# A change to a kernel

A Trainium2 kernel in raw Bass. Each change is traced through the code before it is run; then its result is given, and at the end why.

## The inputs

From the reference program:

~~~python
kernel_name = 'mk_macaron_d2_jaxref_r8_3f34ee'
~~~

The reference program's inputs, by name, type and shape:

~~~text
L0_attn_X: float32 [8, 256, 128]
L0_attn_Wq: float32 [128, 1024]
L0_attn_Wk: float32 [128, 256]
L0_attn_Wv: float32 [128, 256]
L0_attn_Wo: float32 [1024, 128]
L0_ffn_Wg: float32 [128, 8]
L0_ffn_bg: float32 [8]
L0_ffn_W0: float32 [8, 128, 512]
L0_ffn_b0: float32 [8, 512]
L0_ffn_W1: float32 [8, 128, 512]
L0_ffn_b1: float32 [8, 512]
L0_ffn_W2: float32 [8, 512, 128]
L0_ffn_b2: float32 [8, 128]
L1_attn_w: float32 [128]
L1_attn_u: float32 [128]
L1_attn_rk: float32 [128]
L1_attn_rv: float32 [128]
L1_attn_rr: float32 [128]
L1_attn_crk: float32 [128]
L1_attn_crr: float32 [128]
L1_attn_Wk: float32 [128, 128]
L1_attn_Wv: float32 [128, 128]
L1_attn_Wr: float32 [128, 128]
L1_attn_Wck: float32 [512, 128]
L1_attn_Wcv: float32 [128, 512]
L1_attn_Wcr: float32 [128, 128]
L1_attn_ln1_g: float32 [128]
L1_attn_ln1_b: float32 [128]
L1_attn_ln2_g: float32 [128]
L1_attn_ln2_b: float32 [128]
L1_ffn_W1: float32 [8, 128, 512]
L1_ffn_b1: float32 [8, 512]
L1_ffn_W2: float32 [8, 512, 128]
L1_ffn_b2: float32 [8, 128]
L1_ffn_gate_W: float32 [128, 8]
L1_ffn_shared_W: float32 [128, 128]
L1_ffn_shared_b: float32 [128]
L1_ffn_gamma: float32 [128]
L1_ffn_beta: float32 [128]
~~~

## The kernel

This version passes the check below. Parts that the changes do not touch are left out, as marked.

~~~python
import concourse.bass as bass
from concourse import mybir
from contextlib import ExitStack
F32 = mybir.dt.float32
R32 = mybir.dt.float32r
U32 = mybir.dt.uint32
I32 = mybir.dt.int32
ALU = mybir.AluOpType
ACT = mybir.ActivationFunctionType
AX = mybir.AxisListType
P = 128
B, T, D = 8, 256, 128
NT = B * T // P
NBLK = 4
TPB = NT // NBLK
BC = TPB * P
E = 8
HC = 4
EPS = 1e-5
TS = P
NTILE = (2 * NT * P + E * (TS - 1)) // TS
NA = -(-NTILE // 2) * 2
SLOTS_BASE = 2 * NT * P
WSLOTS, XSLOTS, PIECES, LAG = 5, 6, 4, 3
BEHIND = 3
PLACES, PLAG, OUT, HIDS = 7, 7, 4, 12
# ... lines 27 to 45 left out
class Moe:
    def __init__(self, name, gated):
        self.name, self.gated = name, gated
        self.ups = 2 if gated else 1
        self.cols = GLU_COLS if gated else MLP_COLS
        self.places = WSLOTS if gated else PLACES
# ... lines 52 to 55 left out
        self.combine_scale = 0.5 if gated else 1.0
        self.func = ACT.Silu if gated else ACT.Gelu
def turns_of(slots, i):
    return len(range(i, NTILE, slots))
def signals_of_one_use(kind, what):
    if kind in ("glu", "mlp"):
        per = {"_up": HC * NTILE, "_act": HC * NTILE, "_hid": HC * NTILE, "_dn": HC * NTILE, "_gT": NTILE, "_xt": NTILE,
               "_ysb": NTILE, "_yT": NTILE, "_yo": NTILE, "_xn_out": 16 * NBLK, "_logits": 1, "_scattered": 16 * NTILE, "_incl": 1, "_offs": 1,
               "_te": 1, "_pos": 1, "_onehot": PIECES, "_table": 1, "_idx": 1, "_gap": 1, "_tanh": 1}
        places = WSLOTS if kind == "glu" else PLACES
        for i in range(places):
            per[f"_w_in{i}"] = 16 * turns_of(places, i)
        for i in range(XSLOTS):
# ... lines 69 to 78 stand in the diff
    def shared(self, what):
        return self.kind in ("glu", "mlp") and what not in OF_ONE_KIND
    def __add__(self, what):
        return ("moe" if self.shared(what) else self.kind) + what
    def at(self, what, value):
        return value + (self.moe_use if self.shared(what) else self.use) * signals_of_one_use(self.kind, what)
def later(value):
    return not isinstance(value, int) or value > 0
def build_program(nc, x_in, glu_pack, glu_gate, glu_gate_b, mlp_pack, mlp_gate, mlp_shared, mlp_rows,
                  attn_pack, rwkv_pack, rwkv_cols, out, stages=("glu", "attn", "glu", "mlp", "rwkv", "mlp")):
    ctx = ExitStack()
    with ctx:
        def sb(name, shape, dt=F32):
            return ctx.enter_context(nc.sbuf_tensor(name, shape, dt))
        sems = {}
        def sem(name):
            if name not in sems:
                sems[name] = ctx.enter_context(nc.semaphore(name))
            return sems[name]
        x_tok = sb("x_tok", [P, NT, D])
# ... lines 99 to 112 stand in the diff
        xn_tok = sb("xn_tok", [P, 2, TPB, D])
        xn_dram = nc.dram_tensor("xn_rows", [NT * P, D], F32)
        v_rows = nc.dram_tensor("v_rows", [2 * NBLK * 2 * XAW, 256], F32)
        y_dram = nc.dram_tensor("y_rows", [NTILE * TS, D], F32)
        banks = [ctx.enter_context(nc.psum_tensor(f"bank{i}", [P, 512], F32)) for i in range(8)]
# ... lines 118 to 137 left out
        shared_raw = sb("shared_raw", [P, D + 1])
        shared_row = sb("shared_row", [1, TPB * D])
        half_gamma = sb("half_gamma", [P, D])
        half_beta = sb("half_beta", [P, D])
# ... lines 142 to 163 left out
        w_tok = sb("w_tok", [P, 2, NT])
# ... lines 165 to 175 left out
        xm_tok, xT_sb, wt, eq_a, oh_a, oh_b, xg, xt, act_ring, hid, yt, yo, y_in, sh_tok, mix_w, cv_w = shared_place(
# ... lines 177 to 195 left out
        (xa, xb_f, xin, kf, vf, rf, mm, t1, t2, ss, aa, qf, zf, relu, kc, sig, outs) = shared_place(
            ("xa", [P, 2, 2, T + 1], F32), ("xb", [P, 2, 2, T + 1], F32), ("xin", [P, NT, D], F32),
            ("kf", [P, B, T], F32), ("vf", [P, B, T], F32), ("rf", [P, B, T], F32), ("mm", [P, B, T + 1], F32),
            ("t1", [P, B, T], F32), ("t2", [P, B, T], F32), ("ss", [P, B, T + 1], F32), ("aa", [P, B, T + 1], F32),
            ("qf", [P, B, T], F32), ("zf", [P, B, T], F32), ("relu", [P, 2, BC], F32), ("kc", [P, 4, BC], F32), ("sig", [P, 2, BC], F32),
            ("outs", [P, 2, BC], F32))
        order = [(Stage(kind, stages[:n].count(kind), sum(k in ("glu", "mlp") for k in stages[:n])), kind)
                 for n, kind in enumerate(stages)]
        def prepared(n):
            return n > 0 and order[n][1] == "rwkv" and order[n - 1][1] == "mlp"
        def feeds(n):
            return n + 1 < len(order) and prepared(n + 1)
        def x_done(n):
            return sem("x_loaded") if n < 0 else sem(order[n][0] + "_x_done")
# ... lines 210 to 212 left out
        def link(ins):
            chain[0] += 1
            ins.then_inc(sem("dve_chain"), 1)
            nc.vector.wait_ge(sem("dve_chain"), chain[0])
        block = ctx.enter_context(nc.Block())
        def rstd_pool(pool, st, name, n, slot=0):
            pool.wait_ge(sem(st + name + "_var"), st.at(name + "_var", n + 1))
            pool.tensor_tensor(rstd[:, slot, :], var_eps[:, slot, :], neghalf[:, :], ALU.pow).then_inc(
                sem(st + name + "_rstd"), 1)
# ... lines 222 to 225 left out
        def moments(v, st, name, src, slot=0):
            for t in range(TPB):
                ins = nc.vector.bn_stats(stats[:, slot, t, :], src(t))
            link(ins)
            for t in range(TPB):
                ins = nc.vector.bn_aggr(meanvar[:, slot, t, :], stats[:, slot, t, :])
            link(ins)
            nc.vector.tensor_scalar_add(var_eps[:, slot, :], meanvar[:, slot, :, 1], EPS).then_inc(
                sem(st + name + "_var"), 1)
        def normalise(v, st, name, src, n, slot=0, dst=None):
            v.wait_ge(sem(st + name + "_rstd"), st.at(name + "_rstd", n + 1))
            dst = dst or (lambda t: xn_tok[:, slot, t, :])
            for t in range(TPB):
                ins = nc.vector.tensor_scalar(dst(t), src(t), meanvar[:, slot, t, 0:1], rstd[:, slot, t:t + 1],
                                              ALU.subtract, ALU.mult)
            return ins
        def layernorm(v, st, name, src, n, dst=None):
# ... lines 243 to 248 left out
        def tile_weights(sp, n, st, m, j):
# ... lines 250 to 254 left out
            sp.dma_start(weight(m, j, 0, m.cols), pack[:, bass.ds(e * m.cols, m.cols)]).then_inc(
                sem(st + f"_w_in{slot}"), 16)
        def zero_values(sp):
            sp.wait_ge(sem("zero_rows_set"), 1)
            runs = 2 * NBLK * 2
            for first, count in ((0, LEFT), (LEFT + T, XAW - LEFT - T)):
                sp.dma_start(bass.AP(v_rows, first * 256, [[XAW * 256, runs], [256, count], [1, 256]]),
                             zero_rows[0:runs, :].unsqueeze(1).broadcast_to([runs, count, 256])).then_inc(
                    sem("v_zero"), 16)
        def moe_sp(sp, n, st, m):
# ... lines 265 to 278 left out
            sp.wait_ge(sem(st + "_scattered"), st.at("_scattered", 16 * NTILE))
# ... lines 280 to 284 left out
            for b in range(NBLK):
                src = y_dram.ap()[0:2 * NT * P, :].rearrange("(k p t) d -> p k t d", k=2, p=P)[:, :, TPB * b:TPB * (b + 1), :]
                for k in range(2):
                    sp.dma_start(y_in[:, k, TPB * b:TPB * (b + 1), :], src[:, k, :, :]).then_inc(
                        sem(st + f"_y_in{k}{b}"), 16)
        def xg_place(m, j):
            return j if not m.gated else j % XSLOTS
        def gather(pool, n, st, m, j):
            slot = j % XSLOTS
            if j >= XSLOTS and not m.gated:
# ... lines 295 to 301 left out
        def scatter(pool, n, st, m, j):
            pool.wait_ge(sem(st + "_yo"), st.at("_yo", j + 1))
            pool.indirect_dma_start(
                out=y_dram.ap()[0:2 * NT * P, :], out_offset=bass.IndirectOffsetOnAxis(ap=sidx[:, j:j + 1], axis=0),
                in_=yo[:, j, :], in_offset=None, bounds_check=SLOTS_BASE - 1, oob_is_err=False).then_inc(
                sem(st + "_scattered"), 16)
        def attn_weight(i):
            c, rest = divmod(i, 2)
            cols = slice(c * 512, (c + 1) * 512)
            nc.vector.wait_ge(sem("attn_in"), 16)
            if rest:
                nc.vector.wait_ge(sem("attn_w_ready"), i)
                ins = nc.vector.tensor_tensor(al[:, cols], attn_raw[:, cols], ah[:, cols].bitcast(F32), ALU.subtract)
# ... lines 315 to 317 left out
        def moe_pool(pool, n, st, m):
            for b in range(NBLK):
                pool.wait_ge(sem(st + "_in_var"), st.at("_in_var", b + 1))
                pool.tensor_tensor(scale_in[:, b, :], var_eps[:, b % 2, :], neghalf[:, :], ALU.pow).then_inc(
                    sem(st + "_in_rstd"), 1)
            pool.wait_ge(sem(st + "_xn_out"), st.at("_xn_out", 16 * NBLK))
            pool.wait_ge(sem(st + "_idx"), st.at("_idx", 1))
            if not m.gated:
                for j in range(NTILE):
# ... lines 327 to 334 stand in the diff
            for j in range(NTILE):
                if j + XSLOTS < NTILE:
                    gather(pool, n, st, m, j + XSLOTS)
                if j >= BEHIND:
# ... lines 339 to 344 stand in the diff
                act.activation(xT_sb[:, b, :], TRS[b % 2][:, :], ACT.Copy).then_inc(sem(st + "_xT_sb"), 1)
            def norm(b):
                act.wait_ge(sem(st + "_in_shift"), st.at("_in_shift", b + 1))
                for t in range(TPB):
                    ins = act.activation(xm_tok[:, TPB * b + t, :], x_tok[:, TPB * b + t, :], ACT.Identity,
                                         bias=shift_in[:, b, t:t + 1], scale=scale_in[:, b, t:t + 1])
# ... lines 351 to 357 left out
            act.activation(tanh_gap[:, :], gap[:, :], ACT.Tanh, scale=0.5).then_inc(sem(st + "_tanh"), 1)
            if not m.gated:
                for b in range(NBLK):
                    act.wait_ge(sem(st + "_shared"), st.at("_shared", b + 1))
                    act.activation(sh_tok[:, TPB * b:TPB * (b + 1), :],
# ... lines 363 to 368 stand in the diff
                if j >= 2:
                    act.wait_ge(sem(st + "_up"), st.at("_up", HC * (j - 1)))
                act.activation(xt[:, j % 2, :], XT, ACT.Copy).then_inc(sem(st + "_xt"), 1)
            def chunk(j, c):
                k = HC * j + c
# ... lines 374 to 376 left out
                act.activation(act_ring[:, k % 4, :], banks[k % 4][:, 0:TS], m.func,
                               bias=weight(m, j, m.bias_act + c, 1)).then_inc(sem(st + "_act"), 1)
            def tile_out(j):
# ... lines 380 to 382 left out
                act.activation(yt[:, j % 2, :], YD[j % 2], ACT.Identity,
                               bias=weight(m, j, m.bias_out, 1)).then_inc(sem(st + "_ysb"), 1)
# ... lines 385 to 395 left out
        def plain_tiles_act(act, n, st, m):
            def tile_in(j):
# ... lines 398 to 400 left out
                act.activation(xt[:, j % 4, :], turned_in(j), ACT.Copy).then_inc(sem(st + "_xt"), 1)
            def chunk(j, c):
# ... lines 403 to 406 left out
                act.activation(hid[:, k % HIDS, :], banks[j % 3][:, c * TS:(c + 1) * TS], m.func,
                               bias=weight(m, j, m.bias_act + c, 1)).then_inc(sem(st + "_hid"), 1)
            def tile_out(j):
# ... lines 410 to 412 left out
                act.activation(yt[:, j % 3, :], YD[j % 2], ACT.Identity,
                               bias=weight(m, j, m.bias_out, 1)).then_inc(sem(st + "_ysb"), 1)
# ... lines 415 to 424 left out
        def moe_pe(pe, n, st, m):
# ... lines 426 to 440 left out
            if n:
                pe.wait_ge(x_done(n - 1), x_at(n - 1, NBLK))
# ... lines 443 to 457 left out
            def shared(b):
# ... lines 459 to 462 left out
                ins.then_inc(sem(st + "_shared"), 1)
# ... lines 464 to 481 left out
        def gated_tiles_pe(pe, n, st, m):
# ... lines 483 to 488 left out
            def up(j, c):
                k, slot = HC * j + c, j % m.places
                if c == 0:
                    pe.wait_ge(sem(st + "_xt"), st.at("_xt", j + 1))
                    pe.wait_ge(sem(st + f"_w_in{slot}"), st.at(f"_w_in{slot}", 16 * (j // m.places + 1)))
# ... lines 494 to 526 left out
        def plain_tiles_pe(pe, n, st, m):
            def tile_in(j):
                slot = j % XSLOTS
                pe.wait_ge(sem(st + f"_xg_in{slot}"), st.at(f"_xg_in{slot}", 16 * (j // XSLOTS + 1)))
                if j == 2:
                    pe.wait_ge(sem(st + "_shared_act"), st.at("_shared_act", NBLK))
# ... lines 533 to 537 left out
            def up(j, c):
                slot = j % m.places
                if c == 0:
                    pe.wait_ge(sem(st + "_xt"), st.at("_xt", j + 1))
                    pe.wait_ge(sem(st + f"_w_in{slot}"), st.at(f"_w_in{slot}", 16 * (j // m.places + 1)))
                    if j >= 3:
                        pe.wait_ge(sem(st + "_hid"), st.at("_hid", HC * (j - 2)))
                    else:
                        pe.wait_ge(sem(st + "_shared_act"), st.at("_shared_act", j + 1))
# ... lines 547 to 580 left out
        def masks(v):
# ... lines 582 to 598 left out
            nc.vector.tensor_scalar(mask[:, :, :], seen[:, :, :], -1.0, -HIDDEN, ALU.add, ALU.mult).then_inc(
# ... lines 600 to 607 left out
        def moe_dve(v, n, st, m):
            def tokens(b):
                return lambda t: x_tok[:, TPB * b + t, :]
            def enter_moments(b):
                v.wait_ge(x_done(n - 1), x_at(n - 1, b + 1))
                moments(v, st, "_in", tokens(b), b % 2)
            def enter_norm(b):
                v.wait_ge(sem(st + "_in_rstd"), st.at("_in_rstd", b + 1))
                nc.vector.scalar_tensor_tensor(shift_in[:, b, :], meanvar[:, b % 2, :, 0], -1.0, scale_in[:, b, :],
                                               ALU.mult, ALU.mult).then_inc(sem(st + "_in_shift"), 1)
# ... lines 618 to 635 left out
            for k in range(2):
                link(nc.vector.tensor_reduce(top[:, k, :], logits[:, :, :].rearrange(flip), AX.X, ALU.max))
                if k:
                    nc.vector.tensor_tensor(gap[:, :], top[:, 0, :], top[:, 1, :], ALU.subtract).then_inc(
# ... lines 640 to 674 left out
            per = 2 * NT // PIECES
            for i in range(PIECES):
# ... lines 677 to 682 left out
                nc.vector.tensor_tensor(oh_a[:, us, :], eq_a[:, us, :], code[:, us].unsqueeze(2).broadcast_to(hi),
                                        ALU.mult).then_inc(sem(st + "_onehot"), 1)
# ... lines 685 to 690 left out
            link(nc.vector.tensor_scalar(w_tok[:, 1, :], tanh_gap[:, :], -s, s, ALU.mult, ALU.add))
            if not m.gated:
                for b in range(NBLK):
                    tb = slice(TPB * b, TPB * (b + 1))
                    v.wait_ge(sem(st + "_shared_act"), st.at("_shared_act", b + 1))
                    nc.vector.tensor_scalar_mul(sh_tok[:, tb, :], sh_tok[:, tb, :], 0.5)
                    link(nc.vector.tensor_tensor(x_tok[:, tb, :], x_tok[:, tb, :],
                                                 half_beta[:, :].unsqueeze(1).broadcast_to([P, TPB, D]), ALU.add))
            if n == 0:
                constants(v)
            def chunk(j, c):
                k = HC * j + c
                v.wait_ge(sem(st + "_act"), st.at("_act", k + 1))
                if k >= 4:
                    v.wait_ge(sem(st + "_dn"), st.at("_dn", k - 3))
                nc.vector.scalar_tensor_tensor(
                    hid[:, k % 4, :], banks[k % 4][:, TS:2 * TS], weight(m, j, m.bias_lin + c, 1),
                    act_ring[:, k % 4, :], ALU.add, ALU.mult).then_inc(sem(st + "_hid"), 1)
            def tile_out(j):
                v.wait_ge(sem(st + "_yT"), st.at("_yT", j + 1))
                nc.vector.tensor_copy(yo[:, j, :], YO if m.gated else turned_out(j)).then_inc(sem(st + "_yo"), 1)
            late = 2 if m.gated else OUT
            for j in range(NTILE):
                if m.gated:
# ... lines 715 to 718 left out
                if m.gated:
                    chunk(j, 2)
                    chunk(j, 3)
                if n == 0 and 8 <= j < 8 + 2 * OCOL // 512:
                    attn_weight(j - 8)
                if feeds(n) and 8 <= j < 8 + 11:
# ... lines 725 to 761 stand in the diff
        NI = len(ITEMS)
        def evacuated(number, by_dve):
            whole, rest = divmod(number, NI)
            mine = [x[0] == "K" if by_dve else x[0] != "K" for x in ITEMS]
            return whole * sum(mine) + sum(mine[:rest])
# ... lines 767 to 795 left out
        def attn_pool(pool, n, st, m):
            if n:
                pool.wait_ge(x_done(n - 1), x_at(n - 1, NBLK))
# ... lines 799 to 805 left out
            def normal(u):
                pool.wait_ge(sem(st + "_rowinv"), st.at("_rowinv", u + 1))
                pr = probs[0:ROWS, u % 4, :, :]
                pool.tensor_tensor(pr, pr, rowinv[0:ROWS, u % 4, :].unsqueeze(2).broadcast_to([ROWS, 8, KEYS]),
                                   ALU.mult).then_inc(sem(st + "_probs"), 1)
# ... lines 811 to 818 left out
        def attn_act(act, n, st, m):
            def enter(i):
# ... lines 821 to 823 left out
                act.activation(xa_h[:, :], banks[7][:, :], ACT.Copy).then_inc(sem(st + "_xh"), 1)
# ... lines 825 to 851 left out
            def turned(u):
# ... lines 853 to 855 left out
                act.activation(probsT[:, u % 2, :], banks[2 + u % 2][:, 0:4 * ROWS], ACT.Copy).then_inc(
                    sem(st + "_probsT_read"), 1)
            def mixed(u):
                i, q = u // QB, u % QB
                act.wait_ge(sem(st + "_y"), st.at("_y", u + 1))
                if q == 0 and i:
                    act.wait_ge(sem(st + "_wo_T"), st.at("_wo_T", i))
                act.activation(y_sb[:, :, :, q * QW:(q + 1) * QW].rearrange("p s j w -> p (s j) w"),
                               banks[4][:, 0:4 * ROWS].rearrange("p (g w) -> p g w", w=QW), ACT.Copy).then_inc(
                    sem(st + "_y_read"), 1)
            def leave(i):
                act.wait_ge(sem(st + "_wo_T"), st.at("_wo_T", i + 1))
                act.activation(wo_T[:, :], banks[7][:, :], ACT.Copy).then_inc(sem(st + "_wo_T_read"), 1)
# ... lines 869 to 895 left out
        def attn_pe(pe, n, st, m):
            def enter(i):
# ... lines 898 to 900 left out
                if i >= 3:
                    pe.wait_ge(x_done(n), x_at(n, i - 2))
# ... lines 903 to 951 left out
            def mix(u):
                i, q = u // QB, u % QB
                if q % VG == 0:
                    per = 128 if q == 0 else 64
                    pe.wait_ge(sem(st + f"_v_in{i % 2}{q // VG}"), per * (i // 2 + 1))
# ... lines 957 to 965 left out
            def leave(i):
                pe.wait_ge(sem(st + "_y_read"), st.at("_y_read", QB * (i + 1)))
                pe.wait_ge(sem(st + "_xl"), st.at("_xl", min(i + 3, NBLK)))
                if i:
                    pe.wait_ge(x_done(n), x_at(n, i))
# ... lines 971 to 978 left out
            if n:
                pe.wait_ge(x_done(n - 1), x_at(n - 1, NBLK))
# ... lines 981 to 1007 left out
        def attn_dve(v, n, st, m):
            def enter(i):
                v.wait_ge(x_done(n - 1), x_at(n - 1, i + 1))
# ... lines 1011 to 1015 left out
            def low(i):
                v.wait_ge(sem(st + "_xh"), st.at("_xh", i + 1))
                nc.vector.tensor_tensor(xa_l[:, :], banks[7][:, :], xa_h[:, :].bitcast(F32), ALU.subtract).then_inc(
# ... lines 1019 to 1043 left out
            def centre(u):
# ... lines 1045 to 1049 left out
                nc.vector.tensor_tensor(scores[0:ROWS, u % 2, :, :], sc,
                                        rowmax[0:ROWS, u % 2, :].unsqueeze(2).broadcast_to(wide),
                                        ALU.subtract).then_inc(sem(st + "_centred"), 1)
# ... lines 1053 to 1059 left out
            def leave(i):
                v.wait_ge(sem(st + "_wo"), st.at("_wo", i + 1))
                xb = x_tok[:, TPB * i:TPB * (i + 1), :]
                nc.vector.tensor_tensor(xb, xb, banks[7][:, :].rearrange("p (t d) -> p t d", d=D),
                                        ALU.add).then_inc(x_done(n), 1)
# ... lines 1065 to 1096 left out
        def rwkv_weight(i):
            nc.vector.wait_ge(sem("rwkv_in"), 16)
            if i < 10:
                side, j = divmod(i, 5)
                lo, hi = ((KW, VW), (VW, RW), (RW, CKW), (CKW, CRW), (CRW, CVW))[j]
                scale = mix_cols[:, C_RK + j:C_RK + j + 1] if side == 0 else one_minus[:, j:j + 1]
                ins = nc.vector.tensor_scalar_mul(mix_w[:, side, lo:hi], rwkv_in[:, lo:hi], scale)
# ... lines 1104 to 1106 left out
        def rwkv_sp(sp, n, st, m):
            if not prepared(n):
                if n:
                    sp.wait_ge(x_done(n - 1), x_at(n - 1, NBLK))
                rwkv_raw(sp)
        def seqs(b):
            return slice(2 * b, 2 * b + 2)
# ... lines 1114 to 1131 stand in the diff
                pool.tensor_tensor(zf[:, seqs(b), :], vf[:, seqs(b), :], aa[:, seqs(b), 0:T], ALU.subtract)
                pool.tensor_tensor(vf[:, seqs(b), :], vf[:, seqs(b), :], aa[:, seqs(b), 0:T], ALU.add).then_inc(
                    sem(st + "_va"), 1)
            def second_power(b):
                rstd_pool(pool, st, "_ln2", b, 2)
            def outer_residual(b):
# ... lines 1138 to 1151 stand in the diff
                outer_residual(b)
        def rwkv_act(act, n, st, m):
            def enter(b):
                act.wait_ge(sem(st + "_xaT"), st.at("_xaT", b + 1))
                if b >= 2:
                    act.wait_ge(sem(st + "_kvr"), st.at("_kvr", 3 * (b - 1)))
                act.activation(xa[:, b % 2, :, 1:T + 1], two(banks[6][:, :]), ACT.Identity, scale=mix_cols[:, C_G1:C_G1 + 1],
                               bias=mix_cols[:, C_B1:C_B1 + 1]).then_inc(sem(st + "_xa"), 1)
            def take(b, j):
                dst, scale = ((kf, 1.0), (vf, 0.25), (rf, 1.0))[j]
                act.wait_ge(sem(st + "_kvr"), st.at("_kvr", 3 * b + j + 1))
                act.activation(dst[:, seqs(b), :], two(banks[j][:, :]), ACT.Copy, scale=scale).then_inc(
                    sem(st + "_kvr_read"), 1)
            def decays(b, r):
                act.wait_ge(sem(st + "_clip"), st.at("_clip", CLIPS.index((b, r)) + 1))
                act.activation(t1[:, seqs(b), :], t1[:, seqs(b), :], ACT.Exp, scale=-1.0)
# ... lines 1168 to 1171 left out
            def shares(b):
                act.wait_ge(sem(st + "_clip"), st.at("_clip", CLIPS.index((b, 1)) + 1))
                act.activation(qf[:, seqs(b), :], kf[:, seqs(b), :], ACT.Tanh, scale=0.5, bias=half_u[:, :]).then_inc(
                    sem(st + "_q"), 1)
            def gate(b):
                act.wait_ge(sem(st + "_kvr_read"), st.at("_kvr_read", 3 * b + 3))
                act.activation(rf[:, seqs(b), :], rf[:, seqs(b), :], ACT.Tanh, scale=0.5).then_inc(sem(st + "_gate"), 1)
            def second(b):
# ... lines 1180 to 1182 left out
                act.activation(xb_f[:, b % 2, :, 1:T + 1], two(banks[6][:, :]), ACT.Identity,
                               scale=mix_cols[:, C_G2:C_G2 + 1], bias=mix_cols[:, C_B2:C_B2 + 1]).then_inc(
# ... lines 1185 to 1193 left out
            def out_gate(b):
                act.wait_ge(sem(st + "_cr"), st.at("_cr", b + 1))
                if b >= 2:
                    act.wait_ge(sem(st + "_out"), st.at("_out", b - 1))
                act.activation(sig[:, b % 2, :], banks[2][:, :], ACT.Tanh, scale=0.5).then_inc(sem(st + "_sig"), 1)
# ... lines 1199 to 1258 left out
        def rwkv_pe(pe, n, st, m):
# ... lines 1260 to 1271 left out
            def project(b, j):
# ... lines 1273 to 1276 left out
                shifted(banks[j][:, :], slice(c, c + P), xa[:, b % 2, :, :]).then_inc(sem(st + "_kvr"), 1)
# ... lines 1278 to 1290 left out
            def up(b, c):
# ... lines 1292 to 1295 left out
                shifted(banks[3 + k % 2][:, :], slice(CKW + c * P, CKW + (c + 1) * P), xb_f[:, b % 2, :, :]).then_inc(
# ... lines 1297 to 1309 left out
            def down(b, c):
                k = HC * b + c
                pe.wait_ge(sem(st + "_kc"), st.at("_kc", k + 1))
                if c == 0 and b:
                    pe.wait_ge(sem(st + "_out"), st.at("_out", b))
                for t in range(TPB):
                    ins = nc.tensor.matmul(banks[5][:, t * P:(t + 1) * P], kc[:, k % 4, t * P:(t + 1) * P],
# ... lines 1317 to 1323 stand in the diff
            enter(0)
            project(0, 0)
            project(0, 1)
            project(0, 2)
            enter(1)
# ... lines 1329 to 1352 left out
                    second(b + 1)
                down(b, 2)
                down(b, 3)
        CLIPS = [(0, 0), (1, 0), (0, 1), (2, 0), (1, 1), (3, 0), (2, 1), (3, 1)]
        def rwkv_dve(v, n, st, m):
# ... lines 1358 to 1373 stand in the diff
                if b:
# ... lines 1375 to 1381 stand in the diff
                gap = kf[:, seqs(b), :]
                nc.vector.tensor_scalar_max(t1[:, seqs(b), :], gap, 0.0)
                nc.vector.tensor_scalar_min(t2[:, seqs(b), :], gap, 0.0).then_inc(sem(st + "_clip"), 1)
            def peaks(b):
                if b == 0:
                    v.wait_ge(sem(st + "_pad"), st.at("_pad", 5))
                v.wait_ge(sem(st + "_kvr_read"), st.at("_kvr_read", 3 * b + 1))
                for s in range(2 * b, 2 * b + 2):
                    ins = nc.vector.tensor_tensor_scan(mm[:, s, 1:T + 1], kf[:, s, :], w_cols, NEG_INF, ALU.max, ALU.add)
                link(ins)
                link(nc.vector.tensor_tensor(kf[:, seqs(b), :], kf[:, seqs(b), :], mm[:, seqs(b), 0:T], ALU.subtract))
                clips(b)
            def sums(b):
                v.wait_ge(sem(st + "_decay0"), st.at("_decay0", b + 1))
                for s in range(2 * b, 2 * b + 2):
                    ins = nc.vector.tensor_tensor_scan(ss[:, s, 1:T + 1], t1[:, s, :], t2[:, s, :], 1.0, ALU.mult, ALU.add)
                ins.then_inc(sem(st + "_ss"), 1)
            def gaps(b):
                v.wait_ge(sem(st + "_ln_ss"), st.at("_ln_ss", b + 1))
                link(nc.vector.tensor_tensor(kf[:, seqs(b), :], kf[:, seqs(b), :], qf[:, seqs(b), :], ALU.subtract))
                clips(b)
            def mixes(b):
                v.wait_ge(sem(st + "_decay1"), st.at("_decay1", b + 1))
                v.wait_ge(sem(st + "_kvr_read"), st.at("_kvr_read", 3 * b + 2))
                link(nc.vector.tensor_tensor(t2[:, seqs(b), :], t2[:, seqs(b), :], vf[:, seqs(b), :], ALU.mult))
                for s in range(2 * b, 2 * b + 2):
                    ins = nc.vector.tensor_tensor_scan(aa[:, s, 1:T + 1], t1[:, s, :], t2[:, s, :], 0.0, ALU.mult, ALU.add)
                ins.then_inc(sem(st + "_aa"), 1)
            def gated(b):
# ... lines 1411 to 1413 left out
                link(nc.vector.tensor_tensor(z, z, qf[:, seqs(b), :], ALU.mult))
                link(nc.vector.tensor_tensor(z, z, vf[:, seqs(b), :], ALU.add))
                v.wait_ge(sem(st + "_gate"), st.at("_gate", b + 1))
                nc.vector.scalar_tensor_tensor(z, rf[:, seqs(b), :], 1.0, z, ALU.add, ALU.mult).then_inc(sem(st + "_z"), 1)
            def first_sum(b):
                v.wait_ge(sem(st + "_zT"), st.at("_zT", b + 1))
                v.wait_ge(sem(st + "_xin"), st.at("_xin", b + 1))
                x1 = xin[:, TPB * b:TPB * (b + 1), :]
                nc.vector.tensor_tensor(x1, x1, banks[7][:, :].rearrange("p (t d) -> p t d", d=D), ALU.add).then_inc(
                    sem(st + "_x1"), 1)
                v.wait_ge(sem(st + "_x1"), st.at("_x1", b + 1))
                moments(v, st, "_ln2", lambda t: xin[:, TPB * b + t, :], 2)
            def second_norm(b):
                if b:
                    v.wait_ge(sem(st + "_xbT"), st.at("_xbT", b))
                normalise(v, st, "_ln2", lambda t: xin[:, TPB * b + t, :], b, 2,
                          lambda t: xn_tok[:, 1, t, :]).then_inc(sem(st + "_ln2_norm"), 1)
            def leave(b):
                v.wait_ge(sem(st + "_cv"), st.at("_cv", HC * (b + 1)))
                v.wait_ge(sem(st + "_sig"), st.at("_sig", b + 1))
                nc.vector.scalar_tensor_tensor(outs[:, b % 2, :], sig[:, b % 2, :], 1.0, banks[5][:, :], ALU.add,
                                               ALU.mult).then_inc(sem(st + "_out"), 1)
                v.wait_ge(sem(st + "_out"), st.at("_out", b + 1))
                v.wait_ge(sem(st + "_x_x1"), st.at("_x_x1", b + 1))
                xb = x_tok[:, TPB * b:TPB * (b + 1), :]
                nc.vector.tensor_tensor(xb, xb, outs[:, b % 2, :].rearrange("p (t d) -> p t d", d=D), ALU.add).then_inc(
                    x_done(n), 1)
# ... lines 1441 to 1454 stand in the diff
            norm_in(3)
            sums(1)
            mixes(0)
            peaks(2)
            gated(0)
# ... lines 1460 to 1464 left out
            peaks(3)
            gated(1)
# ... lines 1467 to 1472 left out
            gated(2)
# ... lines 1474 to 1477 left out
            gated(3)
# ... lines 1479 to 1483 left out
        GLU, MLP = Moe("glu", True), Moe("mlp", False)
# ... lines 1485 to 1489 left out
        def _(sp):
# ... lines 1491 to 1495 left out
            sp.dma_start(gate_bias[:, :], glu_gate_b.broadcast_to([P, E])).then_inc(sem("first_gate_in"), 16)
            sp.dma_start(gate_raw["mlp"][:, :], mlp_gate).then_inc(sem("small_in"), 16)
            sp.dma_start(shared_raw[:, :], mlp_shared).then_inc(sem("small_in"), 16)
            sp.dma_start(half_gamma[:, :], mlp_rows[0:1, :].broadcast_to([P, D])).then_inc(sem("small_in"), 16)
            sp.dma_start(half_beta[:, :], mlp_rows[1:2, :].broadcast_to([P, D])).then_inc(sem("small_in"), 16)
# ... lines 1501 to 1505 left out
            for b in range(NBLK):
                sp.wait_ge(x_done(len(order) - 1), x_at(len(order) - 1, b + 1))
                sp.dma_start(out.rearrange("b (t p) d -> p (b t) d", p=P)[:, TPB * b:TPB * (b + 1), :],
                             x_tok[:, TPB * b:TPB * (b + 1), :]).then_inc(sem("stored"), 16)
# ... lines 1510 to 1555 left out
def _layout(i):
# ... lines 1557 to 1561 left out
    def pack(ups, down, biases):
        per = []
# ... lines 1564 to 1566 left out
        return np.ascontiguousarray(np.concatenate(per, axis=1))
# ... lines 1568 to 1594 left out
~~~

## The check

Each version is built for the chip and then run in the instruction-level simulator with its race detector on. The run must end, and the outputs must be finite and agree with the reference within bounds. A version can fail by a data race, a semaphore race, a deadlock, NaN or inf, wrong values, a read of memory that it has not written, or a refusal by the build. The simulator fills memory that was never written with NaN and refuses most reads of bytes that still belong to an earlier tile. The race detector takes semaphore waits and drains, with what follows from them, as order. Queue order serves between TensorE's matmuls and transposes, except in the row-tile case below; on another engine it does not order a compute instruction's write after an earlier compute instruction's read, whatever the distance. It also counts as data races, when nothing orders them, two engines on one PSUM bank and 32-partition quadrant, reads included; two matmuls from different row tiles of one tiling mode into one bank and quadrant; and two Pool instructions in which different Q7 cores both read or both write the same 16 partitions, the cores being counted from each operand's start partition. A wait on an engine's compute instruction covers its earlier compute instructions. Most reads of SBUF or PSUM bytes last written under another tensor's name are refused, padding included.

## Change 1, to the kernel above

~~~diff
--- before.py
+++ after.py
@@ -69,10 +69,12 @@
             per[f"_xg_in{i}"] = 16 * turns_of(XSLOTS, i)
         for b in range(NBLK):
             per[f"_y_in0{b}"] = per[f"_y_in1{b}"] = 16
+        per["_y_first"] = per["_y_sum"] = NBLK - 1
         return per.get(what, NBLK)
     return NBLK
-OF_ONE_KIND = ("_act", "_shared", "_shared_act", "_out_var", "_out_rstd") + tuple(f"_w_in{i}" for i in range(PLACES)) + tuple(
-    f"_y_in{k}{b}" for k in range(2) for b in range(NBLK)) + ("_scattered", "_pos")
+OF_ONE_KIND = ("_act", "_shared", "_shared_act", "_out_var", "_out_rstd", "_out_shift", "_out_norm", "_out_gamma") + tuple(
+    f"_w_in{i}" for i in range(PLACES))
+OUT_SLOT, IN_SLOT, SLOTS = 3, 3 + NBLK, 3 + 2 * NBLK
 class Stage:
     def __init__(self, kind, use, moe_use):
         self.kind, self.use, self.moe_use = kind, use, moe_use
@@ -99,14 +101,14 @@
         ident = sb("ident", [P, P])
         one = sb("one", [P, 1])
         neghalf = sb("neghalf", [P, TPB])
-        stats = sb("stats", [P, 3, TPB, 6])
-        meanvar = sb("meanvar", [P, 3, TPB, 2])
-        var_eps = sb("var_eps", [P, 3, TPB])
-        rstd = sb("rstd", [P, 3, TPB])
+        stats = sb("stats", [P, SLOTS, TPB, 6])
+        meanvar = sb("meanvar", [P, SLOTS, TPB, 2])
+        var_eps = sb("var_eps", [P, SLOTS, TPB])
+        rstd = sb("rstd", [P, SLOTS, TPB])
         scale_in = sb("scale_in", [P, NBLK, TPB])
         shift_in = sb("shift_in", [P, NBLK, TPB])
-        var2 = sb("var2", [P, 2, 2, TPB])
-        rstd2 = sb("rstd2", [P, 2, 2, TPB])
+        var2 = sb("var2", [P, NBLK, 2, TPB])
+        rstd2 = sb("rstd2", [P, NBLK, 2, TPB])
         mix_cols = sb("mix_cols", [P, N_COLS])
         one_minus = sb("one_minus", [P, 5])
         half_u = sb("half_u", [P, 1])
@@ -327,8 +329,17 @@
                     gather(pool, n, st, m, j)
                 for j in range(NTILE):
                     scatter(pool, n, st, m, j)
-                for b in range(NBLK):
-                    rstd_pool(pool, st, "_out", b, b % 2)
+                sums_pool(pool, n, st, m)
+                if not feeds(n):
+                    power, gamma = plain_tail_pool(pool, n, st)
+                    power(0)
+                    power(1)
+                    gamma(0)
+                    power(2)
+                    gamma(1)
+                    power(3)
+                    gamma(2)
+                    gamma(3)
                 return
             for j in range(XSLOTS):
                 gather(pool, n, st, m, j)
@@ -339,6 +350,69 @@
                     scatter(pool, n, st, m, j - BEHIND)
             for j in range(NTILE - BEHIND, NTILE):
                 scatter(pool, n, st, m, j)
+            sums_pool(pool, n, st, m)
+        def tail_block(b):
+            return slice(TPB * b, TPB * (b + 1))
+        def sums_pool(pool, n, st, m):
+            onto = x_tok if m.gated else sh_tok
+            for b in range(1, NBLK):
+                tb = tail_block(b)
+                pool.wait_ge(sem(st + "_y_first"), st.at("_y_first", b))
+                pool.tensor_tensor(onto[:, tb, :], onto[:, tb, :], y_in[:, 0, tb, :], ALU.add).then_inc(
+                    sem(st + "_y_sum"), 1)
+        def plain_tail_pool(pool, n, st):
+            def power(b):
+                rstd_pool(pool, st, "_out", b, OUT_SLOT + b)
+            def gamma(b):
+                tb = tail_block(b)
+                pool.wait_ge(sem(st + "_out_norm"), st.at("_out_norm", b + 1))
+                pool.tensor_tensor(sh_tok[:, tb, :], sh_tok[:, tb, :],
+                                   half_gamma[:, :].unsqueeze(1).broadcast_to([P, TPB, D]), ALU.mult).then_inc(
+                    sem(st + "_out_gamma"), 1)
+            return power, gamma
+        def tail_act(act, n, st, m):
+            for b in range(1, NBLK):
+                act.wait_ge(sem(st + f"_y_in0{b}"), st.at(f"_y_in0{b}", 16))
+                for t in range(TPB * b, TPB * (b + 1)):
+                    ins = act.activation(y_in[:, 0, t, :], y_in[:, 0, t, :], ACT.Copy, scale=w_tok[:, 0, t:t + 1])
+                ins.then_inc(sem(st + "_y_first"), 1)
+            if m.gated:
+                return
+            for b in range(NBLK):
+                act.wait_ge(sem(st + "_out_shift"), st.at("_out_shift", b + 1))
+                for t in range(TPB):
+                    at = sh_tok[:, TPB * b + t, :]
+                    ins = act.activation(at, at, ACT.Identity, bias=shift_in[:, b, t:t + 1],
+                                         scale=rstd[:, OUT_SLOT + b, t:t + 1])
+                ins.then_inc(sem(st + "_out_norm"), 1)
+        def mixed(v, n, st, m, b):
+            onto = x_tok if m.gated else sh_tok
+            for k in range(2):
+                if k == 0 and b:
+                    v.wait_ge(sem(st + "_y_sum"), st.at("_y_sum", b))
+                    continue
+                v.wait_ge(sem(st + f"_y_in{k}{b}"), st.at(f"_y_in{k}{b}", 16))
+                for t in range(TPB * b, TPB * (b + 1)):
+                    ins = nc.vector.scalar_tensor_tensor(onto[:, t, :], y_in[:, k, t, :], w_tok[:, k, t:t + 1],
+                                                         onto[:, t, :], ALU.mult, ALU.add)
+                if k == 0:
+                    link(ins)
+            return ins
+        def plain_tail_dve(v, n, st, m):
+            def out_moments(b):
+                link(mixed(v, n, st, m, b))
+                moments(v, st, "_out", lambda t: sh_tok[:, TPB * b + t, :], OUT_SLOT + b)
+            def out_shift(b):
+                v.wait_ge(sem(st + "_out_rstd"), st.at("_out_rstd", b + 1))
+                nc.vector.scalar_tensor_tensor(shift_in[:, b, :], meanvar[:, OUT_SLOT + b, :, 0], -1.0,
+                                               rstd[:, OUT_SLOT + b, :], ALU.mult, ALU.mult).then_inc(
+                    sem(st + "_out_shift"), 1)
+            def out_add(b):
+                tb = tail_block(b)
+                v.wait_ge(sem(st + "_out_gamma"), st.at("_out_gamma", b + 1))
+                nc.vector.tensor_tensor(x_tok[:, tb, :], x_tok[:, tb, :], sh_tok[:, tb, :], ALU.add).then_inc(
+                    x_done(n), 1)
+            return out_moments, out_shift, out_add
         def moe_act(act, n, st, m):
             def enter(b):
                 act.wait_ge(sem(st + "_xT"), st.at("_xT", b + 1))
@@ -363,6 +437,7 @@
                                    banks[b][:, :].rearrange("p (t d) -> p t d", d=D), ACT.Gelu).then_inc(
                         sem(st + "_shared_act"), 1)
             (gated_tiles_act if m.gated else plain_tiles_act)(act, n, st, m)
+            tail_act(act, n, st, m)
         def gated_tiles_act(act, n, st, m):
             def tile_in(j):
                 act.wait_ge(sem(st + "_gT"), st.at("_gT", j + 1))
@@ -725,37 +800,25 @@
                     rwkv_weight(j - 8)
             for j in range(NTILE - late, NTILE):
                 tile_out(j)
-            def mixed(b):
-                for k in range(2):
-                    v.wait_ge(sem(st + f"_y_in{k}{b}"), st.at(f"_y_in{k}{b}", 16))
-                    for t in range(TPB * b, TPB * (b + 1)):
-                        onto = x_tok if m.gated else sh_tok
-                        ins = nc.vector.scalar_tensor_tensor(onto[:, t, :], y_in[:, k, t, :], w_tok[:, k, t:t + 1],
-                                                             onto[:, t, :], ALU.mult, ALU.add)
-                    if k == 0:
-                        link(ins)
-                return ins
             if m.gated:
                 for b in range(NBLK):
-                    mixed(b).then_inc(x_done(n), 1)
+                    mixed(v, n, st, m, b).then_inc(x_done(n), 1)
                 return
-            def out_moments(b):
-                link(mixed(b))
-                moments(v, st, "_out", lambda t: sh_tok[:, TPB * b + t, :], b % 2)
-            def out_norm(b):
-                tb = slice(TPB * b, TPB * (b + 1))
-                spread = [P, TPB, D]
-                link(normalise(v, st, "_out", lambda t: sh_tok[:, TPB * b + t, :], b, b % 2,
-                               lambda t: sh_tok[:, TPB * b + t, :]))
-                link(nc.vector.tensor_tensor(sh_tok[:, tb, :], sh_tok[:, tb, :],
-                                             half_gamma[:, :].unsqueeze(1).broadcast_to(spread), ALU.mult))
-                nc.vector.tensor_tensor(x_tok[:, tb, :], x_tok[:, tb, :], sh_tok[:, tb, :], ALU.add).then_inc(
-                    x_done(n), 1)
+            if feeds(n):
+                return
+            out_moments, out_shift, out_add = plain_tail_dve(v, n, st, m)
             out_moments(0)
-            for b in range(NBLK):
-                if b + 1 < NBLK:
-                    out_moments(b + 1)
-                out_norm(b)
+            out_moments(1)
+            out_shift(0)
+            out_moments(2)
+            out_shift(1)
+            out_add(0)
+            out_moments(3)
+            out_shift(2)
+            out_add(1)
+            out_shift(3)
+            out_add(2)
+            out_add(3)
         def attn_items(i):
             return ((), (), ("V0", "V1"), ("K0", "K1"), ("Q0", "Q1"), ("Q2", "Q3"), ("Q4", "Q5"), ("Q6",), ("Q7",))
         ITEMS = [x for slot in attn_items(0) for x in slot]
@@ -1114,18 +1177,18 @@
         def two(ap):
             return ap.rearrange("p (s t) -> p s t", s=2)
         def rwkv_pool(pool, n, st, m):
-            if n:
+            if n and not prepared(n):
                 pool.wait_ge(x_done(n - 1), x_at(n - 1, NBLK))
             def first_powers(b):
                 pool.wait_ge(sem(st + "_in_var"), st.at("_in_var", b + 1))
-                pool.tensor_tensor(rstd2[:, b % 2, :, :], var2[:, b % 2, :, :],
+                pool.tensor_tensor(rstd2[:, b, :, :], var2[:, b, :, :],
                                    neghalf[:, :].unsqueeze(1).broadcast_to([P, 2, TPB]), ALU.pow).then_inc(
                     sem(st + "_in_rstd"), 1)
             def residual(b):
                 pool.wait_ge(sem(st + "_in_rstd"), st.at("_in_rstd", b + 1))
                 for t in range(TPB):
-                    ins = pool.tensor_scalar(xin[:, TPB * b + t, :], x_tok[:, TPB * b + t, :], meanvar[:, b % 2, t, 0:1],
-                                             rstd2[:, b % 2, 0, t:t + 1], ALU.subtract, ALU.mult)
+                    ins = pool.tensor_scalar(xin[:, TPB * b + t, :], x_tok[:, TPB * b + t, :],
+                                             meanvar[:, IN_SLOT + b, t, 0:1], rstd2[:, b, 0, t:t + 1], ALU.subtract, ALU.mult)
                 ins.then_inc(sem(st + "_xin"), 1)
             def sum_and_difference(b):
                 pool.wait_ge(sem(st + "_aa"), st.at("_aa", b + 1))
@@ -1138,14 +1201,32 @@
                 pool.wait_ge(sem(st + "_x1"), st.at("_x1", b + 1))
                 xb, x1 = x_tok[:, TPB * b:TPB * (b + 1), :], xin[:, TPB * b:TPB * (b + 1), :]
                 pool.tensor_tensor(xb, xb, x1, ALU.add).then_inc(sem(st + "_x_x1"), 1)
+            if prepared(n):
+                power, gamma = plain_tail_pool(pool, n - 1, order[n - 1][0])
+                power(0)
+                power(1)
+                gamma(0)
+                power(2)
+                gamma(1)
             first_powers(0)
             for x, value in ((xa[:, :, :, 0:1], 0.0), (xb_f[:, :, :, 0:1], 0.0), (mm[:, :, 0:1], NEG_INF),
                              (ss[:, :, 0:1], 1.0), (aa[:, :, 0:1], 0.0)):
                 pool.memset(x, value).then_inc(sem(st + "_pad"), 1)
-            residual(0)
-            for b in range(1, NBLK):
-                first_powers(b)
-                residual(b)
+            if prepared(n):
+                power(3)
+                gamma(2)
+                first_powers(1)
+                gamma(3)
+                first_powers(2)
+                residual(0)
+                first_powers(3)
+                for b in range(1, NBLK):
+                    residual(b)
+            else:
+                residual(0)
+                for b in range(1, NBLK):
+                    first_powers(b)
+                    residual(b)
             for b in range(NBLK):
                 sum_and_difference(b)
                 second_power(b)
@@ -1317,7 +1398,7 @@
                                            cv_w[:, c * P:(c + 1) * P], start=c == 0 and t == 0,
                                            stop=c == HC - 1 and t == TPB - 1)
                 ins.then_inc(sem(st + "_cv"), 1)
-            if n:
+            if n and not prepared(n):
                 pe.wait_ge(x_done(n - 1), x_at(n - 1, NBLK))
             pe.wait_ge(sem("rwkv_w_ready"), 11)
             pe.wait_ge(sem(st + "_pad"), st.at("_pad", 5))
@@ -1358,16 +1439,14 @@
             w_cols = mix_cols[:, C_W:C_W + 1].broadcast_to([P, T])
             def stats_in(b):
                 v.wait_ge(x_done(n - 1), x_at(n - 1, b + 1))
-                if b >= 2:
-                    v.wait_ge(sem(st + "_xin"), st.at("_xin", b - 1))
                 for t in range(TPB):
-                    ins = nc.vector.bn_stats(stats[:, b % 2, t, :], x_tok[:, TPB * b + t, :])
+                    ins = nc.vector.bn_stats(stats[:, IN_SLOT + b, t, :], x_tok[:, TPB * b + t, :])
                 link(ins)
                 for t in range(TPB):
-                    ins = nc.vector.bn_aggr(meanvar[:, b % 2, t, :], stats[:, b % 2, t, :])
+                    ins = nc.vector.bn_aggr(meanvar[:, IN_SLOT + b, t, :], stats[:, IN_SLOT + b, t, :])
                 link(ins)
-                nc.vector.tensor_scalar_add(var2[:, b % 2, 0, :], meanvar[:, b % 2, :, 1], EPS)
-                nc.vector.tensor_scalar(var2[:, b % 2, 1, :], meanvar[:, b % 2, :, 1], 1.0 + EPS, EPS * EPS, ALU.mult,
+                nc.vector.tensor_scalar_add(var2[:, b, 0, :], meanvar[:, IN_SLOT + b, :, 1], EPS)
+                nc.vector.tensor_scalar(var2[:, b, 1, :], meanvar[:, IN_SLOT + b, :, 1], 1.0 + EPS, EPS * EPS, ALU.mult,
                                         ALU.add).then_inc(sem(st + "_in_var"), 1)
             def norm_in(b):
                 v.wait_ge(sem(st + "_in_rstd"), st.at("_in_rstd", b + 1))
@@ -1375,7 +1454,7 @@
                     v.wait_ge(sem(st + "_xaT"), st.at("_xaT", b))
                 for t in range(TPB):
                     ins = nc.vector.tensor_scalar(xn_tok[:, 0, t, :], x_tok[:, TPB * b + t, :],
-                                                  meanvar[:, b % 2, t, 0:1], rstd2[:, b % 2, 1, t:t + 1],
+                                                  meanvar[:, IN_SLOT + b, t, 0:1], rstd2[:, b, 1, t:t + 1],
                                                   ALU.subtract, ALU.mult)
                 ins.then_inc(sem(st + "_ln1_norm"), 1)
             def clips(b):
@@ -1441,14 +1520,37 @@
             if not prepared(n):
                 for i in range(11):
                     rwkv_weight(i)
-            stats_in(0)
-            norm_in(0)
-            stats_in(1)
-            stats_in(2)
-            norm_in(1)
-            peaks(0)
-            stats_in(3)
-            norm_in(2)
+            if prepared(n):
+                out_moments, out_shift, out_add = plain_tail_dve(v, n - 1, order[n - 1][0], MLP)
+                out_moments(0)
+                out_moments(1)
+                out_shift(0)
+                out_moments(2)
+                out_shift(1)
+                out_add(0)
+                stats_in(0)
+                out_moments(3)
+                out_shift(2)
+                out_add(1)
+                out_shift(3)
+                norm_in(0)
+                stats_in(1)
+                out_add(2)
+                stats_in(2)
+                norm_in(1)
+                peaks(0)
+                out_add(3)
+                stats_in(3)
+                norm_in(2)
+            else:
+                stats_in(0)
+                norm_in(0)
+                stats_in(1)
+                stats_in(2)
+                norm_in(1)
+                peaks(0)
+                stats_in(3)
+                norm_in(2)
             sums(0)
             peaks(1)
             gaps(0)
~~~

### Trace

1. The hunks in order.
- Signals: `_y_first` and `_y_sum` count 3 per use. `_y_in*`, `_scattered` and `_pos` leave `OF_ONE_KIND` and become `moe...`. `_out_shift`, `_out_norm` and `_out_gamma` enter it. Slot constants are 3, 7 and 11.
- Buffers: `stats`, `meanvar`, `var_eps`, `rstd` go from 3 to 11 slots; `var2`, `rstd2` from 2 to 4.
- `moe_pool`: adds `sums_pool` for both kinds and a plain tail of `power`/`gamma` on `sh_tok`.
- New helpers: `tail_act` (`y_in`, `w_tok`, `sh_tok`, `shift_in`, `rstd`), `mixed`, `plain_tail_dve`.
- `moe_dve`: with `feeds(n)` the tail moves into `rwkv_dve`.
- `rwkv_pool` and `rwkv_pe`: the `x_done` wait goes when prepared; the first steps are reordered.
- `rwkv_dve`: own statistics slots, the `_xin` wait is removed, the tail is interleaved.

2. Semaphore arithmetic. The stages are glu, attn, glu, mlp, rwkv, mlp, so `moe_use` is 0, 1, 2, 3 for the moe stages. `_y_in0{b}` gains 16 in each, and `at` gives 16, 32, 48, 64. `_scattered` gains 16*39=624 per use. `_y_first` and `_y_sum` gain exactly 3, from `range(1, NBLK)` in ACT and Pool, in both kinds. The `_out_*` names run only in mlp, 4 per use, with `use` 0 at n=3 and 1 at n=5. `rwkv_dve` passes `n - 1` as well as `order[n - 1][0]`, which is the mlp Stage, so its x_done goes to `x_done(3)`. Every count closes.

3. Can a later use's increment meet an earlier wait now that names are shared? The next `_y_in` DMA is issued after `sp.wait_ge(sem(st + "_scattered")...)` of the next use. That needs next-use `_yo` from DVE, which follows `v.wait_ge(sem(st + "_y_sum"), ...)`, itself after ACT's wait on `_y_in0{b}`. The `_y_in1{b}` wait is on DVE directly. `_scattered` increments of the next use need the previous `x_done`, hence SP's past wait. The explicit waits all use `at`. Ordered.

4. The split sum, b=1. ACT waits `_y_in01`, scales `y_in[:, 0, 4..7, :]` in place by `w_tok[:, 0, t:t+1]`, increments `_y_first`. Was `w_tok` written? The DMA follows all scatters, those follow `_yo`, and DVE wrote `w_tok` before its tiles, so yes. Pool waits `_y_first` 1 and adds onto `sh_tok` or `x_tok`. The earlier DVE `sh_tok *= 0.5` is covered by the `_yo` waits; ACT's reads of `x_tok` in `norm` are covered by `_y_first`. DVE waits `_y_sum` 1, then `_y_in11`, then adds k=1. b=3 runs the same with 3. b=0 keeps the two DVE passes with a `link` between. In `mixed` with b>=1, `ins` comes from k=1, so the return is defined. All operands are SBUF, which Pool may use. The Trainium skill on ScalarE allows scale and bias as per-partition pointers; it states no exception for Copy.

5. The mlp tail data. `link(mixed(...))` precedes `bn_stats` on `sh_tok`. `moments` fills slot 3+b and increments `_out_var`; Pool's `power(b)` writes `rstd[:, 3+b]`; DVE's `out_shift` waits `_out_rstd` and writes `shift_in[:, b, :]`; ACT waits `_out_shift`, which covers both Pool's `rstd` (DVE waited for it) and DVE's `bn_stats` reads of `sh_tok` before the in-place write. Pool `gamma` waits `_out_norm`, DVE `out_add` waits `_out_gamma`. Is the old `shift_in` still being read by ACT's entry `norm`? DVE has waited `_shared_act`, later in ACT's order. At n=5, `enter_norm` overwrites after n=3's `_out_gamma` waits. Algebra: x*rstd - mean*rstd, times gamma, plus the earlier half-beta: unchanged.

6. Progress at n=5. DVE: m0, m1, shift0 (power0), m2, shift1 (power1), add0 (gamma0, from shift0), m3, shift2 (power2), add1 (gamma1), shift3 (power3), add2, add3. Pool: p0, p1, g0, p2, g1, p3, g2, g3. Pool's p2 needs m2, before add0; p3 needs m3, before shift2. No cycle. `_y_sum` needs only ACT's first loop and SP, both before the tail.

7. Progress at n=3 into rwkv. Pool: p0, p1, g0, p2, g1, first_powers(0), pads, p3, g2, first_powers(1), g3, first_powers(2), residual(0), first_powers(3), residuals. DVE: add0, stats_in(0), m3, shift2, add1, shift3, norm_in(0), stats_in(1), add2, stats_in(2), norm_in(1), peaks(0), add3, stats_in(3), norm_in(2).
- first_powers(0) needs stats_in(0), preceding m3; p3 then serves shift3.
- norm_in(0) needs first_powers(0): done.
- norm_in(1) needs first_powers(1), after g2, served by shift2 and ACT.
- peaks(0) needs `_kvr_read` 1 from ACT, which finishes all of `tail_act` first; its last wait is `_out_shift` 4, and shift3 is earlier on DVE.
- add3 needs g3, behind first_powers(1), whose `_in_var` 2 came from stats_in(1).
- norm_in(2) needs first_powers(2), fed by stats_in(2).
The middle and last trips close.

8. Removed waits. Pool's pads now land while the tail lives. Do `xa, xb, mm, ss, aa` overlap live `y_in` or `sh_tok`? The rwkv group in order, by summed sizes alone: xa 0, xb 4112, xin 8224, kf 16416, vf 24608, rf 32800, mm 40992, t1 49216, t2 57408, ss 65600, aa 73824, ending 82048. The declarations of the moe group are left out. From uses: xm 8192, xT about 8192, wt about 30 KB, xg 39*512=19968, xt 2048, ring 2048, hid 6144, yt 1536, yo 19968; if placed in the named order, `y_in` starts no lower than about 98 KB, with `sh_tok` after it. The early rwkv writes end at about 82 KB. The later `qf`, `zf`, `relu`, `kc`, `sig`, `outs` come after DVE's add3 or Pool's g3. `qf` for gaps(0) needs `_ss` from sums(0), after add3.

9. Are the dead moe bytes beneath released? Pool passed `_out_var` 1, which DVE signals after a `_y_in` wait, hence after all scatters read `yo`, all PE tiles and ACT evacuations. So pads are safe. PE waits `_pad` 5, inheriting this for its banks; the tail uses no PSUM, so no bank conflict. ACT's `xa`, `kf` writes follow `_out_shift`.

10. rwkv slots. `meanvar[:, 7+b]`, `var2[:, b]`, `rstd2[:, b]` are each written once, so the dropped `_xin` wait has nothing to guard. Pool's `residual(b)` reads `x_tok` after an `_in_var` wait, itself after the `x_done` wait. `outer_residual(b)` writes after `_x1`, past DVE's `norm_in(b)`.

11. Gated stages into attention: DVE completes all `_y_sum` waits before `attn_dve`, and Pool and PE still wait for four `x_done`. Space: 768+256+128+128+64+64=1408 bytes more per partition; the total cannot be formed, and the growth is small. Semaphore names fall on balance (nine names merged away, five added).

12. Weighing. No fault is established. The riskiest access is the pad memsets under a live tail, closed by `power(0)`'s `_out_var` wait for the dead bytes and by the layout estimate for `y_in` and `sh_tok`, whose declaring lines are left out. The forecast is that the version passes.

Verdict before the run: it passes the check (chance of passing: 83 in 100).

### Result

The version deadlocked.

~~~text
DeadlockException: Deadlock detected!
simulate(): machine quiescent with 30 timeline(s) still parked — deadlock:
  core 0 I-12016: parked on SemWait { wait: SyncWait { sync_type: semaphore, id: 175, ant_name: Some("rwkv_pad"), wait_mode: sem_ge_imm, wait_value: Some(5), wait_reg: None }, receive_overhead_ns: 12 }
  core 0 I-15599: parked on SemWait { wait: SyncWait { sync_type: semaphore, id: 248, ant_name: Some("mlp_out_rstd"), wait_mode: sem_ge_imm, wait_value: Some(1), wait_reg: None }, receive_overhead_ns: 7 }
  core 0 I-1960: parked on SemWait { wait: SyncWait { sync_type: semaphore, id: 105, ant_name: Some("moe_in_norm"), wait_mode: sem_ge_imm, wait_value: Some(13), wait_reg: None }, receive_overhead_ns: 0 }
  core 0 I-3645: parked on SemWait { wait: SyncWait { sync_type: semaphore, id: 171, ant_name: Some("mlp_out_norm"), wait_mode: sem_ge_imm, wait_value: Some(1), wait_reg: None }, receive_overhead_ns: 35 }
[cut]
~~~

## Trying a fix

The printed part of the cut message shows a wait for `mlp_out_rstd` at 1 and one for `mlp_out_norm` at 1. The first is DVE's in `out_shift(0)`, the second Pool's in `gamma(0)`, which stands behind `power(0)`. So Pool has issued the power, yet DVE sees no count. `rstd_pool` signals `sem(st + name + "_rstd")`: Python forms `st + "_out"` first, `"_out"` is not in `OF_ONE_KIND`, and the result is `moe_out_rstd`. The new `sem(st + "_out_rstd")` gives `mlp_out_rstd`, which nothing increments. The old `normalise` joined the name in the same two steps. ACT, Pool and PE's `rwkv_pad` wait follow from DVE's stop. The repair must make DVE wait on Pool's semaphore. The new wait alone is mismatched; `moments` and `rstd_pool` agree on `moe_out_var`, so changing it is enough.

~~~diff
--- before.py
+++ after.py
@@ -404,5 +404,5 @@
                 moments(v, st, "_out", lambda t: sh_tok[:, TPB * b + t, :], OUT_SLOT + b)
             def out_shift(b):
-                v.wait_ge(sem(st + "_out_rstd"), st.at("_out_rstd", b + 1))
+                v.wait_ge(sem(st + "_out" + "_rstd"), st.at("_out_rstd", b + 1))
                 nc.vector.scalar_tensor_tensor(shift_in[:, b, :], meanvar[:, OUT_SLOT + b, :, 0], -1.0,
                                                rstd[:, OUT_SLOT + b, :], ALU.mult, ALU.mult).then_inc(
~~~

DVE now waits on `moe_out_rstd`, which only the mlp stages raise, four times each; `at` asks for 1 to 4 and then 5 to 8, so the counts close in both tails. The patch adds no semaphore name and no space. The deadlock stopped the run before the reordered tail, so a race or an overlap of `y_in` or `sh_tok` with early rwkv writes may still show; the layout rests on left-out lines. A pass is more likely than not. Chance of passing: 77 in 100.

The patched version passed the check.

The run confirms the cause and the one-line cure; the patched version was not run on a chip. It gives up nothing of the change and adds no order beyond the handover intended. "Before the reordered tail" is inexact: DVE stopped inside it, at `out_shift(0)`, after `out_moments(0)` and `out_moments(1)`. `rstd_pool` and `normalise` could instead both join `name + "_rstd"` first, an edit that no run tested.

## Why change 1 failed

The rule comes from `Stage.__add__`: it picks the prefix from the suffix of that one addition and returns a plain string, so later additions cannot change the prefix. Two sides that split a listed suffix differently can name two semaphores, as they do here for `_out_rstd`. Before the change both sides were helpers that split it alike, which protected the wait.

A chip would hang too: the Trainium skill's page on debugging hangs lists unsatisfiable semaphore waits as a cause.

The trace in hindsight. Step 5 went wrong: "Pool's `power(b)` writes `rstd[:, 3+b]`; DVE's `out_shift` waits `_out_rstd`". It assumed that both sides name one semaphore. Running the two expressions through `return ("moe" if self.shared(what) else self.kind) + what` would have shown two names.

Step 2 checked `at` and the counts but not the names. Its "Every count closes" is false for `mlp_out_rstd`, which is waited on and never incremented. Steps 6 and 7 built on this: "shift0 (power0)" and "p3 then serves shift3" do not hold in the failing version. Their order of calls has no cycle once the name is mended, as the passing run of the patched version shows.

Step 11 counted five new semaphore names; the mistaken one is a sixth. Step 12 ranked the pad memsets as the main risk, and the passing run reported no fault there.

To carry over. When semaphore names are built by an overloaded `+` that branches on the suffix, evaluate the full string on both the increment and the wait side, addition by addition, as well as the counts. A change that replaces a helper's wait with a hand-written one is one place where the two sides can part.
